# A change to a kernel

A Trainium2 kernel in raw Bass. Each change is traced through the code before it is run; then its result is given, and at the end why.

## The inputs

From the reference program:

~~~python
kernel_name = 'mk_adaln_d1_jaxref_r8_901e31'
~~~

The reference program's inputs, by name, type and shape:

~~~text
L0_attn_x: float32 [32, 256, 128]
L0_attn_Wq: float32 [128, 128]
L0_attn_bq: float32 [128]
L0_attn_Wk: float32 [128, 128]
L0_attn_bk: float32 [128]
L0_attn_Wv: float32 [128, 128]
L0_attn_bv: float32 [128]
L0_attn_temperature: float32 [16, 1, 1]
L0_ffn_w_gate: float32 [352, 128]
L0_ffn_w_up: float32 [352, 128]
L0_ffn_w_down: float32 [128, 352]
L0_c: float32 [32, 128]
L0_wmod: float32 [128, 768]
~~~

## The kernel

This version passes the check below. Parts that the changes do not touch are left out, as marked.

~~~python
from contextlib import ExitStack
import concourse.bass as bass
from concourse import mybir
from concourse.alu_op_type import AluOpType as ALU
F32 = mybir.dt.float32
F32R = mybir.dt.float32r
I32 = mybir.dt.int32
ACT = mybir.ActivationFunctionType
AX = mybir.AxisListType
NB, T, D = 32, 256, 128
H, DH = 16, 8
G, R = 4, 4
UNITS = 8
FF = 352
FT = [128, 128, FF - 256]
QB = 16
NW = 2 * 3 * D + FF
EPS = 1e-5
# ... lines 19 to 25 stand in the diff
def adaln_block(nc, x, wq, bq, wk, bk, wv, bv, temperature, w_gate, w_up, w_down, c, wmod, out):
    with ExitStack() as ctx:
        def sb(name, shape, dt=F32):
            return ctx.enter_context(nc.sbuf_tensor(name, shape, dt))
        def sem(name):
            return ctx.enter_context(nc.semaphore(name))
        split_dram = nc.dram_tensor("split_dram", (2, 2, 2, 128, T), F32, kind="Internal").ap()
        mod_dram = nc.dram_tensor("mod_dram", (NB, 4 * D), F32, kind="Internal").ap()
        ident = sb("ident", [128, 128])
        w_q = sb("w_q", [128, D])
        w_kv = sb("w_kv", [128, 2, D])
        b_q = sb("b_q", [128, 1])
        b_kv = sb("b_kv", [128, 2, D])
        temp = sb("temp", [128, 1])
        minus_half = sb("minus_half", [128, 2])
        c_rows = sb("c_rows", [NB, D])
# ... lines 42 to 53 left out
        wgu_T = sb("wgu_T", [128, 2, FF])
# ... lines 55 to 58 left out
        mv1, mv2 = sb("mv1", [128, 2, 2]), sb("mv2", [128, 2, 2])
        ve1, ve2 = sb("ve1", [128, 2]), sb("ve2", [128, 2])
        rstd1, rstd2 = sb("rstd1", [128, 2]), sb("rstd2", [128, 2])
        xn = sb("xn", [128, 2, D])
        hT = sb("hT", [128, T])
        kv = sb("kv", [128, 2, T])
        kv_hi = sb("kv_hi", [128, 2, T], F32R)
        kv_lo = sb("kv_lo", [128, 2, T], F32R)
        k_stack = [sb(f"k_stack{i}", [128, H, T], F32R) for i in range(2)]
        v_stack = [sb(f"v_stack{i}", [128, G, T], F32R) for i in range(2)]
        q_T = sb("q_T", [128, 4, 2, 128])
        q_z = [sb(f"q_z{i}", [128, 2, G, R, 32]) for i in range(2)]
        neg_max = sb("neg_max", [128, 2, H * 2])
        row_sum = sb("row_sum", [128, 2, H, 2])
        inv_sum = sb("inv_sum", [128, H, 2])
        probs = [sb(f"probs{i}", [128, H, 2, T]) for i in range(2)]
        gated = sb("gated", [128, 2, D])
        x1 = sb("x1", [128, 4, 2, D])
        h2_c = sb("h2_c", [128, 2, D])
        h2 = sb("h2", [128, 2 * D])
        h2_q, h2_mag = sb("h2_q", [128, 2 * D]), sb("h2_mag", [128, 2 * D])
        h2_am, h2_sc, h2_rs = (sb(f"h2_{n}", [128, 2 * D // QB]) for n in ("am", "sc", "rs"))
        h2_T = sb("h2_T", [128, T])
        tanh_g = sb("tanh_g", [128, 2, FF])
        silu_g = sb("silu_g", [128, 2, FF])
        hid = sb("hid", [128, 2 * FF])
        hid_q, hid_mag = sb("hid_q", [128, 2 * FF]), sb("hid_mag", [128, 2 * FF])
        hid_am, hid_sc, hid_rs = (sb(f"hid_{n}", [128, 2 * FF // QB]) for n in ("am", "sc", "rs"))
        hid_T = sb("hid_T", [128, 2, 3, 128])
        ffn_g = sb("ffn_g", [128, 2, D])
        out_t = sb("out_t", [128, 2, 2, D])
        score_ps = ctx.enter_context(nc.psum_tensor("score_ps", [128, 4, 2, T], F32))
        bank_x, bank_y, bank_g, bank_u = (
            ctx.enter_context(nc.psum_tensor(f"bank_{n}", [128, 512], F32)) for n in "xygu")
        weights_in = sem("weights_in")
        zeroed, ident_made, const_made, ff_rows_in = (
            sem(n) for n in ("zeroed", "ident_made", "const_made", "ff_rows_in"))
        pre_pe, pre_act, pre_dve, mod_stored = (
            sem(n) for n in ("pre_pe", "pre_act", "pre_dve", "mod_stored"))
        x_loaded = [sem(f"x_loaded{i}") for i in range(2)]
        mod_loaded = [sem(f"mod_loaded{i}") for i in range(2)]
        split_stored = [sem(f"split_stored{i}") for i in range(2)]
        stack_loaded = [sem(f"stack_loaded{i}") for i in range(2)]
        out_stored = [sem(f"out_stored{i}") for i in range(2)]
        stat_a, stat_b = sem("stat_a"), sem("stat_b")
        stat2_a, stat2_b = sem("stat2_a"), sem("stat2_b")
        ve1_made, rstd1_made = sem("ve1_made"), sem("rstd1_made")
        ve2_made, rstd2_made = sem("ve2_made"), sem("rstd2_made")
        xn_made, xT_made, hT_made = sem("xn_made"), sem("xT_made"), sem("hT_made")
        kv_ps_made, kv_made = sem("kv_ps_made"), sem("kv_made")
# ... lines 109 to 111 left out
        inv_made, qz_made, mixed = sem("inv_made"), sem("qz_made"), sem("mixed")
        gated_made, x1_made = sem("gated_made"), sem("x1_made")
        h2_c_made, h2_made = sem("h2_c_made"), sem("h2_made")
        h2_am_made, h2_sc_made, h2_rc_made, h2_rs_made, h2_y_made, h2_z_made, h2_mag_made = (
            sem(f"h2_{n}_made") for n in ("am", "sc", "rc", "rs", "y", "z", "mag"))
        h2_t_made, h2_r_made, h2_dq_made = (sem(f"h2_{n}_made") for n in ("t", "r", "dq"))
        h2T_ps_made, h2T_made = sem("h2T_ps_made"), sem("h2T_made")
        gate_ps_made, tanh_made, silu_made, hid_made = (
            [sem(f"{n}{a}") for a in range(2)] for n in ("gate_ps_made", "tanh_made", "silu_made", "hid_made"))
        hid_am_made, hid_sc_made, hid_rc_made, hid_rs_made, hid_y_made, hid_z_made, hid_mag_made = (
            sem(f"hid_{n}_made") for n in ("am", "sc", "rc", "rs", "y", "z", "mag"))
        hid_t_made, hid_r_made, hid_dq_made = (sem(f"hid_{n}_made") for n in ("t", "r", "dq"))
        hidT_ps_made, hidT_made = ([sem(f"{n}{a}") for a in range(2)] for n in ("hidT_ps_made", "hidT_made"))
# ... lines 125 to 127 left out
        down_made, ffn_g_made, out_made = sem("down_made"), sem("ffn_g_made"), sem("out_made")
        block = ctx.enter_context(nc.Block())
        def doing(k, lag):
            return not isinstance(k, int) or 0 <= k - lag < NB
        def wait_batches(eng, s, n, per=1):
            if isinstance(n, int):
                n = min(n, NB)
                if n <= 0:
                    return
            eng.wait_ge(s, n * per)
        def wait_apart(eng, *waits):
            for s, n in waits:
                if not isinstance(n, int) or n > 0:
                    eng.wait_ge(s, n)
                    eng.sem_inc(passed, 1)
        def dma_of(sems, b, copy, per=16):
            p = copy % 2
            if isinstance(b, int) and b < 0:
                return sems[p], 0
            return sems[p], (b - p) * (per // 2) + per
        def wait_dma(eng, sems, b, copy, per=16):
            s, n = dma_of(sems, b, copy, per)
            if not isinstance(n, int) or n > 0:
                eng.wait_ge(s, n)
# ... lines 152 to 159 left out
        def blocks16(t, n):
            return t.rearrange("p (n q) -> p n q", q=QB)
        def spread16(t, n):
            return t.unsqueeze(2).to_broadcast([128, n // QB, QB])
        def diagonal(v):
            full = v.rearrange("p g (r j) -> p g r j", r=R)[:, :, :, 0:DH]
            ap = [list(d) for d in full.ap]
            ap[2][0] += DH
            return bass.AP(tensor=full.tensor, offset=full.offset, ap=ap)
        @block.sync
        def _(sp):
            for dst, src in (
                (c_rows[:, :], c), (w_mod[:, :], wmod), (w_q[:, :], wq),
                (w_kv[:, 0, :], wk), (w_kv[:, 1, :], wv),
                (b_q[:, :], bq.rearrange("(f a) -> f a", a=1)),
                (b_kv[:, 0, :], bk.rearrange("(a f) -> a f", a=1).to_broadcast([128, D])),
                (b_kv[:, 1, :], bv.rearrange("(a f) -> a f", a=1).to_broadcast([128, D])),
            ):
                sp.dma_start(dst, src).then_inc(weights_in, 16)
            for h in range(H):
                sp.dma_start(temp[DH * h:DH * h + DH, :],
                             temperature[h, :, :].to_broadcast([DH, 1])).then_inc(weights_in, 16)
            sp.wait_ge(zeroed, 1)
            for i, w in enumerate((w_gate, w_up)):
                for t, n in enumerate(FT):
                    sp.dma_start(w_ff[0:n, (3 * i + t) * D:(3 * i + t + 1) * D],
                                 w[128 * t:128 * t + n, :]).then_inc(ff_rows_in, 16)
            sp.dma_start(w_ff[:, 6 * D:NW], w_down).then_inc(ff_rows_in, 16)
            def step(k, m):
                if doing(k, 0):
# ... lines 190 to 197 stand in the diff
                            .then_inc(mod_stored, 16)
                        sp.wait_ge(mod_stored, 16)
                    wait_apart(sp, (ffn_g_made, b - 3))
                    sp.dma_start(mod_bc[:, m2, :, :], mod_dram[bass.ds(b, 1), :].to_broadcast([128, 4 * D])
                                 .rearrange("p (n f) -> p n f", n=4)).then_inc(mod_loaded[m2 % 2], 16)
                b, p = k - 1, (m - 1) % 2
                if doing(k, 1):
                    wait_dma(sp, stack_loaded, b - 2, p, 20 * 16)
                    wait_batches(sp, hi_made, b + 1)
                    sp.dma_start(split_dram[p, 0].rearrange("w p n -> p w n"), kv_hi[:, :, :].bitcast(F32))\
                        .then_inc(split_stored[p], 16)
                    wait_batches(sp, lo_made, b + 1)
                    sp.dma_start(split_dram[p, 1].rearrange("w p n -> p w n"), kv_lo[:, :, :].bitcast(F32))\
                        .then_inc(split_stored[p], 16)
                    if isinstance(k, int) and b < 2:
                        sp.wait_ge(zeroed, 4)
                    wait_apart(sp, dma_of(split_stored, b, p, 32),
                               (scored, (b - 1) * UNITS))
                    for s in range(4):
                        k_half = split_dram[p, s // 2, 0].rearrange("(g r j) n -> r j g n", r=R, j=DH)
                        for r in range(R):
                            lo = 32 * s + DH * r
                            sp.dma_start(k_stack[p][lo:lo + DH, r:H:R, :].bitcast(F32), k_half[r])\
                                .then_inc(stack_loaded[p], 16)
# ... lines 222 to 229 stand in the diff
            steps(sp, step)
            for p in range(2):
                sp.wait_ge(out_stored[p], 16 * NB // 2)
        @block.gpsimd
        def _(pool):
            nc.gpsimd.memset(w_ff[:, :], 0.0).then_inc(zeroed, 1)
            nc.gpsimd.memset(ident[:, :], 0.0).then_inc(ident_made, 1)
            nc.gpsimd.memset(minus_half[:, :], -0.5).then_inc(const_made, 1)
            pool.wait_ge(ident_made, 1)
            nc.gpsimd.affine_select(out=ident[:, :], in_=ident[:, :], compare_op=ALU.not_equal, fill=1.0,
                                    base=0, pattern=[[-1, 128]], channel_multiplier=1).then_inc(ident_made, 1)
            nc.gpsimd.memset(k_stack[0][:, :, :].bitcast(F32), 0.0).then_inc(zeroed, 1)
            nc.gpsimd.memset(k_stack[1][:, :, :].bitcast(F32), 0.0).then_inc(zeroed, 1)
            nc.gpsimd.memset(q_z[0][:, :, :, :, :], 0.0).then_inc(const_made, 1)
            nc.gpsimd.memset(q_z[1][:, :, :, :, :], 0.0).then_inc(zeroed, 1)
            def rstd(b, mv, ve, rs, mv_made, made_ve, made, used):
                if isinstance(b, int) and b == 0:
                    pool.wait_ge(const_made, 2)
                wait_apart(pool, (mv_made, 2 * b + 2))
                nc.gpsimd.tensor_scalar(ve[:, :], mv[:, :, 1], 1.0, EPS, ALU.mult, ALU.add).then_inc(made_ve, 1)
                pool.wait_ge(made_ve, b + 1)
                wait_batches(pool, used, b, 2)
                nc.gpsimd.tensor_tensor(rs[:, :], ve[:, :], minus_half[:, :], ALU.pow).then_inc(made, 1)
            def fp4_finish(b, q, mag, sc, n, mag_made, t_made, r_made, dq_made):
                wait_batches(pool, mag_made, b + 1)
                nc.gpsimd.tensor_tensor(q[:, :], q[:, :], mag[:, :], ALU.add).then_inc(t_made, 1)
                pool.wait_ge(t_made, b + 1)
                nc.gpsimd.tensor_tensor(q[:, :], q[:, :], mag[:, :], ALU.subtract).then_inc(r_made, 1)
                pool.wait_ge(r_made, b + 1)
# ... lines 259 to 292 stand in the diff
                               dma_of(split_stored, b - 1, m - 2, 32))
                    nc.gpsimd.tensor_scalar(kv_hi[:, :, :], kv[:, :, :], 1.0, 0.0, ALU.mult, ALU.add)\
                        .then_inc(hi_made, 1)
# ... lines 296 to 308 stand in the diff
            act.wait_ge(pre_pe, 1)
            nc.scalar.activation(c_T[:, :], bank_x[:, 0:NB], ACT.Copy).then_inc(pre_act, 1)
            act.wait_ge(pre_act, 1)
            nc.scalar.activation(c_tanh[:, :], c_T[:, :], ACT.Tanh, scale=0.5).then_inc(pre_act, 1)
            def ff_weights():
                for i, bank in enumerate((bank_g, bank_x)):
                    act.wait_ge(ff_ps_made, 1 + i)
                    nc.scalar.activation(wgu_T[:, i, :], bank[:, 0:FF], ACT.Copy).then_inc(ff_T_made, 1)
                act.wait_ge(ff_ps_made, 3)
                nc.scalar.activation(wd_T[:, 0:2, :], bank_g[:, 0:2 * D].rearrange("p (t n) -> p t n", n=D),
                                     ACT.Copy, scale=0.5).then_inc(ff_T_made, 1)
                nc.scalar.activation(wd_T[0:FT[2], 2, :], bank_g[0:FT[2], 2 * D:3 * D], ACT.Copy, scale=0.5)\
                    .then_inc(ff_T_made, 1)
            def exps(k, m, u):
                b, p = k - 2, m % 2
                act.wait_ge(maxed, b * UNITS + u + 1)
                if u == 0:
                    wait_batches(act, mixed, b - 1)
                for i in range(4):
                    h, a, n = 2 * u + i // 2, i % 2, 4 * u + i
                    nc.scalar.activation(probs[p][:, h, a, :], score_ps[:, 2 * (u % 2) + i // 2, a, :], ACT.Exp,
# ... lines 330 to 336 stand in the diff
                                     ACT.Copy)
                nc.scalar.activation(hid_T[0:FT[2], a, 2, :], bank[0:FT[2], 256:384], ACT.Copy)\
                    .then_inc(hidT_made[a], 1)
            def step(k, m):
# ... lines 341 to 369 stand in the diff
            dve.wait_ge(pre_act, 2)
            nc.vector.scalar_tensor_tensor(out=silu_c[:, :], in0=c_tanh[:, :], scalar=1.0, in1=c_T[:, :],
                                           op0=ALU.add, op1=ALU.mult).then_inc(pre_dve, 1)
            dve.wait_ge(pre_dve, 1)
            nc.vector.tensor_scalar(silu_c[:, :], silu_c[:, :], 0.5, None, ALU.mult).then_inc(pre_dve, 1)
            dve.wait_ge(weights_in, 16 * (8 + H))
            nc.vector.tensor_scalar(b_kv[:, 0, :], b_kv[:, 0, :], temp[:, 0:1], None, ALU.mult).then_inc(pre_dve, 1)
            dve.wait_ge(pre_pe, 2)
            nc.vector.tensor_copy(mod_T[:, 0, :], bank_x[:, 0:NB]).then_inc(pre_dve, 1)
            nc.vector.tensor_scalar(mod_T[:, 1, :], bank_x[:, NB:2 * NB], 1.0, None, ALU.add).then_inc(pre_dve, 1)
            dve.wait_ge(pre_pe, 3)
            rows = bank_y[0:NB, 0:4 * D].rearrange("b (n f) -> b n f", n=4)
            nc.vector.tensor_scalar(mod_rows[:, 0:4:3, :], rows[:, 0:4:3, :], 0.0, 2.0, ALU.is_ge, ALU.mult)\
                .then_inc(pre_dve, 1)
            nc.vector.tensor_scalar(mod_tmp[:, 0:4:3, :].bitcast(I32), rows[:, 0:4:3, :].bitcast(I32),
                                    0x7FFFFFFF, None, ALU.bitwise_and).then_inc(pre_dve, 1)
            nc.vector.tensor_copy(mod_rows[:, 1, :], rows[:, 1, :]).then_inc(pre_dve, 1)
            nc.vector.tensor_scalar(mod_rows[:, 2, :], rows[:, 2, :], 1.0, None, ALU.add).then_inc(pre_dve, 1)
            dve.wait_ge(pre_dve, 9)
            nc.vector.tensor_scalar(mod_tmp[:, 0:4:3, :], mod_tmp[:, 0:4:3, :], 0.25, None, ALU.max)\
                .then_inc(pre_dve, 1)
            dve.wait_ge(pre_dve, 10)
            nc.vector.scalar_tensor_tensor(out=mod_rows[:, 0:4:3, :], in0=mod_rows[:, 0:4:3, :], scalar=-1.0,
                                           in1=mod_tmp[:, 0:4:3, :], op0=ALU.add, op1=ALU.mult)\
                .then_inc(pre_dve, 1)
            def fp4_scales(src, am, sc, rs, n, tiny, sems, at):
                nc.vector.tensor_reduce(am[:, :], blocks16(src[:, :], n), AX.X, ALU.max,
                                        apply_absolute_value=True).then_inc(sems[0], 1)
                dve.wait_ge(sems[0], at[0])
                nc.vector.tensor_scalar(sc[:, :], am[:, :], 1.0 / 6.0, tiny, ALU.mult, ALU.max)\
# ... lines 400 to 403 left out
                nc.vector.tensor_scalar(rs[:, :], rs[:, :], NUDGE, None, ALU.mult).then_inc(sems[3], 1)
            def fp4_magic(q, mag, z_made, z_at, mag_made):
# ... lines 406 to 408 left out
                nc.vector.tensor_scalar(mag[:, :], mag[:, :], 1.5, MAGIC, ALU.max, ALU.mult)\
                    .then_inc(mag_made, 1)
            def ff_weights():
# ... lines 412 to 414 left out
                nc.vector.tensor_tensor(blocks16(w_ff[:, :], NW), blocks16(w_ff[:, :], NW),
                                        spread16(w_rs[:, :], NW), ALU.mult).then_inc(ff_fp4, 1)
                dve.wait_ge(ff_fp4, 5)
                fp4_magic(w_ff, w_mag, ff_fp4, 6, ff_fp4)
                dve.wait_ge(ff_fp4, 7)
                nc.vector.tensor_tensor(w_ff[:, :], w_ff[:, :], w_mag[:, :], ALU.add).then_inc(ff_fp4, 1)
                dve.wait_ge(ff_fp4, 8)
                nc.vector.tensor_tensor(w_ff[:, :], w_ff[:, :], w_mag[:, :], ALU.subtract).then_inc(ff_fp4, 1)
                dve.wait_ge(ff_fp4, 9)
                nc.vector.tensor_tensor(blocks16(w_ff[:, :], NW), blocks16(w_ff[:, :], NW),
                                        spread16(w_sc[:, :], NW), ALU.mult).then_inc(ff_fp4, 1)
            def stats(src, st, mv, b, st_made, mv_made, ve_made):
                for a in range(2):
                    nc.vector.bn_stats(st[:, a, :], src[:, a, :]).then_inc(st_made, 1)
                wait_apart(dve, (st_made, 2 * b + 2),
                           (ve_made, b))
# ... lines 431 to 437 stand in the diff
                                               in1=gate[:, 0:FF], op0=ALU.add, op1=ALU.mult)\
                    .then_inc(silu_made[a], 1)
                dve.wait_ge(silu_made[a], b + 1)
# ... lines 441 to 462 stand in the diff
                        nc.vector.scalar_tensor_tensor(
                            out=h2_c[:, a, :], in0=x1[:, c4, a, :], scalar=mv2[:, a, 0:1],
                            in1=mod_bc[:, c4, 2, :], op0=ALU.subtract, op1=ALU.mult).then_inc(h2_c_made, 1)
                    dve.wait_ge(h2_c_made, 2 * b + 2)
                    wait_batches(dve, h2_y_made, b)
                    for a in range(2):
# ... lines 469 to 496 stand in the diff
                    wait_batches(dve, hid_dq_made, b)
                    fp4_scales(hid, hid_am, hid_sc, hid_rs, n, 2 * TINY,
                               [hid_am_made, hid_sc_made, hid_rc_made, hid_rs_made], [b + 1] * 4)
                    dve.wait_ge(hid_rs_made, b + 1)
# ... lines 501 to 507 stand in the diff
                    ps = bank_y[:, :].rearrange("p (a w n) -> p w a n", a=2, w=2)
                    nc.vector.scalar_tensor_tensor(
                        out=kv[:, 0, :].rearrange("p (a n) -> p a n", a=2), in0=ps[:, 0], scalar=temp[:, 0:1],
                        in1=b_kv[:, 0, :].unsqueeze(1).to_broadcast([128, 2, D]),
                        op0=ALU.mult, op1=ALU.add).then_inc(kv_made, 1)
# ... lines 513 to 526 stand in the diff
                        .then_inc(gated_made, 1)
                    dve.wait_ge(gated_made, b + 1)
                    wait_batches(dve, out_made, b - 3)
                    nc.vector.tensor_tensor(x1[:, c4, :, :], gated[:, :, :], x_in[:, c4, :, :], ALU.add)\
# ... lines 531 to 544 stand in the diff
                        nc.vector.tensor_reduce(
# ... lines 546 to 551 stand in the diff
        @block.tensor
        def _(pe):
            pe.wait_ge(weights_in, 16 * (8 + H))
            pe.wait_ge(ident_made, 2)
            nc.tensor.transpose(bank_x[:, 0:NB], c_rows[:, :], ident[0:NB, 0:NB]).then_inc(pre_pe, 1)
            pe.wait_ge(pre_dve, 2)
            nc.tensor.matmul(bank_x[:, 0:NB], w_mod[:, 0:D], silu_c[:, :], start=True, stop=True)
            nc.tensor.matmul(bank_x[:, NB:2 * NB], w_mod[:, D:2 * D], silu_c[:, :], start=True, stop=True)\
                .then_inc(pre_pe, 1)
            nc.tensor.matmul(bank_y[0:NB, :], silu_c[:, :], w_mod[:, 2 * D:6 * D], start=True, stop=True)\
                .then_inc(pre_pe, 1)
            def ff_weights():
                pe.wait_ge(ff_fp4, 10)
                for i, bank in enumerate((bank_g, bank_x)):
                    for t, n in enumerate(FT):
                        last = nc.tensor.transpose(bank[:, 128 * t:128 * t + n],
                                                   w_ff[0:n, (3 * i + t) * D:(3 * i + t + 1) * D],
                                                   ident[0:n, 0:n])
                    last.then_inc(ff_ps_made, 1)
                pe.wait_ge(ff_T_made, 1)
                for t, n in enumerate(FT):
                    last = nc.tensor.transpose(bank_g[0:n, 128 * t:128 * t + 128],
# ... lines 574 to 580 stand in the diff
                    lo = a * FF + 128 * t
# ... lines 582 to 598 stand in the diff
                    .then_inc(gate_ps_made[a], 1)
            def mix(k, m, half):
# ... lines 601 to 607 stand in the diff
                    for a in range(2):
                        for g in range(G):
                            last = nc.tensor.matmul(bank_g[32 * g:32 * g + 32, 0:T], q_z[p][:, a, g, r, :],
                                                    probs[p][:, R * g + r, a, :], start=(r == 0 and a == 0),
                                                    stop=(r == R - 1 and a == 1), skip_group_check=True)
# ... lines 613 to 667 stand in the diff
                            wait_dma(pe, stack_loaded, b, p, 20 * 16)
                        for i in range(4):
                            h, a = 2 * u + i // 2, i % 2
                            if a == 0:
                                n = 4 * (b * UNITS + u - 2) + 2 * (i // 2 + 1)
                                if not isinstance(n, int) or n > 0:
                                    pe.wait_ge(exped, n)
                            last = nc.tensor.matmul(score_ps[:, 2 * (u % 2) + i // 2, a, :],
# ... lines 676 to 681 stand in the diff
_INS = ["L0_attn_x", "L0_attn_Wq", "L0_attn_bq", "L0_attn_Wk", "L0_attn_bk", "L0_attn_Wv", "L0_attn_bv",
        "L0_attn_temperature", "L0_ffn_w_gate", "L0_ffn_w_up", "L0_ffn_w_down", "L0_c", "L0_wmod"]
def kernel(**inputs):
    import numpy as _np
    import concourse.bacc as _bacc
    from concourse.bass_utils import run_bass_kernel_spmd as _run
    nc = _bacc.Bacc("TRN2", target_bir_lowering=False, num_devices=1)
    arrays, args = {}, []
    for name in _INS:
        a = _np.ascontiguousarray(inputs[name])
        arrays[f"in_{name}_dram"] = a
        args.append(nc.dram_tensor(f"in_{name}_dram", a.shape, mybir.dt.from_np(a.dtype),
                                   kind="ExternalInput").ap())
    out = nc.dram_tensor("out_0_dram", (NB, T, D), F32, kind="ExternalOutput").ap()
    adaln_block(nc, *args, out)
    r = _run(nc, [arrays], core_ids=[0])
    return r.results[0]["out_0_dram"]
~~~

## The check

Each version is built for the chip and then run in the instruction-level simulator with its race detector on. The run must end, and the outputs must be finite and agree with the reference within bounds. A version can fail by a data race, a semaphore race, a deadlock, NaN or inf, wrong values, a read of memory that it has not written, or a refusal by the build. The simulator fills memory that was never written with NaN and refuses most reads of bytes that still belong to an earlier tile.

## Change 1, to the kernel above

~~~diff
--- before.py
+++ after.py
@@ -19,7 +19,7 @@
 TINY = 1e-12
 NUDGE = 1.0 - 2.0 ** -22
 MAGIC = 2.0 ** 22
-STAGES = 7
+STAGES = 8
 LOOP_FROM, UNROLL = STAGES - 1, 4
 LOOP_TO = LOOP_FROM + (NB - LOOP_FROM) // UNROLL * UNROLL
 STEPS = NB + STAGES - 1
@@ -190,8 +190,8 @@
                     wait_apart(sp, (x1_made, k - 3), (xn_made, 2 * (k - 3)))
                     sp.dma_start(x_in[:, m, :, :], x[bass.ds(k, 1)].rearrange(
                         "b (p a) f -> (b p) a f", a=2)).then_inc(x_loaded[m % 2], 16)
-                b, m2 = k - 2, (m - 2) % 4
-                if doing(k, 2):
+                b, m2 = k - 3, (m - 3) % 4
+                if doing(k, 3):
                     if isinstance(k, int) and b == 0:
                         sp.wait_ge(pre_dve, 11)
                         sp.dma_start(mod_dram, mod_rows[:, :, :].rearrange("b n f -> b (n f)"))\
@@ -222,8 +222,8 @@
                         sp.dma_start(v_stack[p][32 * s:32 * s + 32, :, :].bitcast(F32),
                                      split_dram[p, s % 2, 1].rearrange("(g q) n -> q g n", g=G))\
                             .then_inc(stack_loaded[p], 16)
-                b, p = k - 6, (m - 6) % 2
-                if doing(k, 6):
+                b, p = k - 7, (m - 7) % 2
+                if doing(k, 7):
                     wait_apart(sp, (out_made, b + 1))
                     sp.dma_start(out[bass.ds(b, 1)].rearrange("b (p a) f -> (b p) a f", a=2),
                                  out_t[:, p, :, :]).then_inc(out_stored[p], 16)
@@ -259,34 +259,8 @@
                 nc.gpsimd.tensor_tensor(blocks16(q[:, :], n), blocks16(q[:, :], n), spread16(sc[:, :], n),
                                         ALU.mult).then_inc(dq_made, 1)
             def step(k, m):
-                if doing(k, 6):
-                    b = k - 6
-                    wait_batches(pool, ffn_g_made, b + 1)
-                    wait_dma(pool, out_stored, b - 2, m)
-                    nc.gpsimd.tensor_tensor(out_t[:, m % 2, :, :], ffn_g[:, :, :], x1[:, (m - 6) % 4, :, :],
-                                            ALU.add).then_inc(out_made, 1)
                 if doing(k, 4):
-                    b = k - 4
-                    wait_batches(pool, h2_rs_made, b + 1)
-                    wait_batches(pool, h2T_ps_made, b)
-                    n = 2 * D
-                    nc.gpsimd.tensor_tensor(blocks16(h2_q[:, :], n), blocks16(h2[:, :], n),
-                                            spread16(h2_rs[:, :], n), ALU.mult).then_inc(h2_y_made, 1)
-                if doing(k, 3):
-                    b, p = k - 3, (m - 3) % 2
-                    wait_batches(pool, inv_made, b + 1)
-                    wait_batches(pool, mixed, b - 1)
-                    if isinstance(b, int) and b < 2:
-                        pool.wait_ge(zeroed, 4)
-                    for a in range(2):
-                        dst = q_z[p][:, a, :, :, :].rearrange("p g r j -> p g (r j)")
-                        dst = diagonal(dst)
-                        nc.gpsimd.tensor_tensor(
-                            dst, q_T[:, (m - 3) % 4, a, :].rearrange("p (g r j) -> p g r j", g=G, r=R),
-                            inv_sum[:, :, a].rearrange("p (g r) -> p g r", g=G).unsqueeze(3)
-                            .to_broadcast([128, G, R, DH]), ALU.mult).then_inc(qz_made, 1)
-                if doing(k, 4):
-                    fp4_finish(k - 4, h2_q, h2_mag, h2_sc, 2 * D, h2_mag_made, h2_t_made, h2_r_made, h2_dq_made)
+                    rstd(k - 4, mv2, ve2, rstd2, stat2_b, ve2_made, rstd2_made, h2_made)
                 if doing(k, 1):
                     b = k - 1
                     wait_apart(pool, (kv_made, 2 * b + 2),
@@ -296,13 +270,36 @@
                     pool.wait_ge(hi_made, b + 1)
                     nc.gpsimd.tensor_tensor(kv_lo[:, :, :], kv[:, :, :], kv_hi[:, :, :].bitcast(F32), ALU.subtract)\
                         .then_inc(lo_made, 1)
-                if doing(k, 5):
-                    fp4_finish(k - 5, hid_q, hid_mag, hid_sc, 2 * FF, hid_mag_made, hid_t_made, hid_r_made,
+                if doing(k, 6):
+                    fp4_finish(k - 6, hid_q, hid_mag, hid_sc, 2 * FF, hid_mag_made, hid_t_made, hid_r_made,
                                hid_dq_made)
-                if doing(k, 3):
-                    rstd(k - 3, mv2, ve2, rstd2, stat2_b, ve2_made, rstd2_made, h2_made)
+                if doing(k, 7):
+                    b = k - 7
+                    wait_batches(pool, ffn_g_made, b + 1)
+                    wait_dma(pool, out_stored, b - 2, m - 7)
+                    nc.gpsimd.tensor_tensor(out_t[:, (m - 7) % 2, :, :], ffn_g[:, :, :], x1[:, (m - 7) % 4, :, :],
+                                            ALU.add).then_inc(out_made, 1)
                 if doing(k, 0):
                     rstd(k, mv1, ve1, rstd1, stat_b, ve1_made, rstd1_made, xn_made)
+                if doing(k, 3):
+                    b, p = k - 3, (m - 3) % 2
+                    wait_batches(pool, inv_made, b + 1)
+                    wait_batches(pool, mixed, b - 1)
+                    if isinstance(b, int) and b < 2:
+                        pool.wait_ge(zeroed, 4)
+                    for a in range(2):
+                        dst = diagonal(q_z[p][:, a, :, :, :].rearrange("p g r j -> p g (r j)"))
+                        nc.gpsimd.tensor_tensor(
+                            dst, q_T[:, (m - 3) % 4, a, :].rearrange("p (g r j) -> p g r j", g=G, r=R),
+                            inv_sum[:, :, a].rearrange("p (g r) -> p g r", g=G).unsqueeze(3)
+                            .to_broadcast([128, G, R, DH]), ALU.mult).then_inc(qz_made, 1)
+                if doing(k, 4):
+                    b, n = k - 4, 2 * D
+                    wait_batches(pool, h2_rs_made, b + 1)
+                    wait_batches(pool, h2T_ps_made, b)
+                    nc.gpsimd.tensor_tensor(blocks16(h2_q[:, :], n), blocks16(h2[:, :], n),
+                                            spread16(h2_rs[:, :], n), ALU.mult).then_inc(h2_y_made, 1)
+                    fp4_finish(b, h2_q, h2_mag, h2_sc, n, h2_mag_made, h2_t_made, h2_r_made, h2_dq_made)
             steps(pool, step)
         @block.scalar
         def _(act):
@@ -330,7 +327,7 @@
                                          bias=neg_max[:, p, n:n + 1],
                                          accum_out=row_sum[:, p, h, a:a + 1]).then_inc(exped, 1)
             def hidT_copy(k, a, bank):
-                b = k - 5
+                b = k - 6
                 wait_batches(act, hidT_ps_made[a], b + 1)
                 wait_batches(act, down_made, b)
                 nc.scalar.activation(hid_T[:, a, 0:2, :], bank[:, 0:256].rearrange("p (t n) -> p t n", n=128),
@@ -341,29 +338,29 @@
                 for u in range(UNITS):
                     if doing(k, 2):
                         exps(k, m, u)
-                    if u == 2 and doing(k, 1):
+                    if u == 0 and doing(k, 1):
                         b = k - 1
                         wait_batches(act, qT_ps_made, b + 1)
                         wait_batches(act, qz_made, b - 3, 2)
                         nc.scalar.activation(q_T[:, (m - 1) % 4, :, :],
                                              bank_u[:, 0:T].rearrange("p (a n) -> p a n", a=2),
                                              ACT.Identity, bias=b_q[:, 0:1]).then_inc(qT_made, 1)
-                    if u == 4 and doing(k, 4):
-                        b = k - 4
+                    if u == 0 and doing(k, 5):
+                        b = k - 5
                         wait_batches(act, h2T_ps_made, b + 1)
                         wait_batches(act, gate_ps_made[1], b)
-                        nc.scalar.activation(h2_T[:, :], bank_y[:, 0:T], ACT.Copy).then_inc(h2T_made, 1)
-                    if u in (5, 6) and doing(k, 4):
-                        a, b = u - 5, k - 4
+                        nc.scalar.activation(h2_T[:, :], bank_g[:, 0:T], ACT.Copy).then_inc(h2T_made, 1)
+                    if u in (2, 3) and doing(k, 5):
+                        a, b = u - 2, k - 5
                         wait_batches(act, gate_ps_made[a], b + 1)
                         wait_batches(act, silu_made[a], b)
                         nc.scalar.activation(tanh_g[:, a, :], (bank_x, bank_g)[a][:, 0:FF], ACT.Tanh,
                                              scale=0.5).then_inc(tanh_made[a], 1)
+                    if u == 5 and doing(k, 6):
+                        hidT_copy(k, 0, bank_x)
+                        hidT_copy(k, 1, bank_u)
                 if isinstance(k, int) and k == 1:
                     ff_weights()
-                if doing(k, 5):
-                    hidT_copy(k, 0, bank_x)
-                    hidT_copy(k, 1, bank_u)
             steps(act, step)
         @block.vector
         def _(dve):
@@ -431,7 +428,7 @@
                 for a in range(2):
                     nc.vector.bn_aggr(mv[:, a, :], st[:, a, :]).then_inc(mv_made, 1)
             def silu_up(k, a):
-                b = k - 4
+                b = k - 5
                 gate, up = ((bank_x, bank_u), (bank_g, bank_y))[a]
                 wait_batches(dve, tanh_made[a], b + 1)
                 nc.vector.scalar_tensor_tensor(out=silu_g[:, a, :], in0=tanh_g[:, a, :], scalar=1.0,
@@ -441,22 +438,22 @@
                 nc.vector.tensor_tensor(hid[:, a * FF:(a + 1) * FF], silu_g[:, a, :], up[:, 0:FF], ALU.mult)\
                     .then_inc(hid_made[a], 1)
             def tasks(k, m, u):
-                if u == 0 and doing(k, 6):
-                    b, c4 = k - 6, (m - 6) % 4
+                if u == 1 and doing(k, 7):
+                    b, c4 = k - 7, (m - 7) % 4
                     wait_batches(dve, down_made, b + 1)
                     wait_batches(dve, out_made, b)
                     nc.vector.tensor_tensor(
-                        ffn_g[:, :, :], bank_g[:, 0:2 * D].rearrange("p (a n) -> p a n", a=2),
+                        ffn_g[:, :, :], bank_x[:, 0:2 * D].rearrange("p (a n) -> p a n", a=2),
                         mod_bc[:, c4, 3, :].unsqueeze(1).to_broadcast([128, 2, D]), ALU.mult)\
                         .then_inc(ffn_g_made, 1)
-                if u == 0 and doing(k, 1):
-                    b, c4 = k - 1, (m - 1) % 4
+                if u == 5 and doing(k, 0):
+                    b, c4 = k, m
                     wait_batches(dve, rstd1_made, b + 1)
                     wait_batches(dve, xT_made, b)
                     for a in range(2):
                         nc.vector.tensor_scalar(xn[:, a, :], x_in[:, c4, a, :], mv1[:, a, 0:1], rstd1[:, a:a + 1],
                                                 ALU.subtract, ALU.mult).then_inc(xn_made, 1)
-                if u == 0 and doing(k, 4):
+                if u == 2 and doing(k, 4):
                     b, c4 = k - 4, (m - 4) % 4
                     wait_batches(dve, rstd2_made, b + 1)
                     for a in range(2):
@@ -469,28 +466,28 @@
                         nc.vector.scalar_tensor_tensor(
                             out=h2[:, a * D:(a + 1) * D], in0=h2_c[:, a, :], scalar=rstd2[:, a:a + 1],
                             in1=mod_bc[:, c4, 1, :], op0=ALU.mult, op1=ALU.add).then_inc(h2_made, 1)
-                if u == 1 and doing(k, 4):
+                if u == 4 and doing(k, 4):
                     b = k - 4
                     dve.wait_ge(h2_made, 2 * b + 2)
                     wait_batches(dve, h2_dq_made, b)
                     fp4_scales(h2, h2_am, h2_sc, h2_rs, 2 * D, TINY,
                                [h2_am_made, h2_sc_made, h2_rc_made, h2_rs_made], [b + 1] * 4)
-                if u == 2 and doing(k, 1):
-                    b = k - 1
+                if u == 7 and doing(k, 0):
+                    b = k
                     wait_batches(dve, xT_made, b + 1)
                     wait_batches(dve, qT_ps_made, b)
                     nc.vector.tensor_scalar(hT[:, :], bank_y[:, 0:T], mod_T[:, 1, bass.ds(b, 1)],
                                             mod_T[:, 0, bass.ds(b, 1)], ALU.mult, ALU.add).then_inc(hT_made, 1)
-                if u == 2 and doing(k, 3):
+                if u == 3 and doing(k, 3):
                     b, p = k - 3, (m - 3) % 2
                     wait_batches(dve, exped, b + 1, 4 * UNITS)
                     wait_batches(dve, qz_made, b, 2)
                     nc.vector.reciprocal(inv_sum[:, :, :], row_sum[:, p, :, :]).then_inc(inv_made, 1)
-                if u == 2 and doing(k, 4):
+                if u == 6 and doing(k, 4):
                     b = k - 4
                     wait_batches(dve, h2_y_made, b + 1)
                     fp4_magic(h2_q, h2_mag, h2_z_made, b + 1, h2_mag_made)
-                if u == 3 and doing(k, 5):
+                if u == 6 and doing(k, 5):
                     b, n = k - 5, 2 * FF
                     dve.wait_ge(hid_made[1], b + 1)
                     dve.wait_ge(hid_made[0], b + 1)
@@ -501,7 +498,7 @@
                     wait_batches(dve, hidT_ps_made[1], b)
                     nc.vector.tensor_tensor(blocks16(hid_q[:, :], n), blocks16(hid[:, :], n),
                                             spread16(hid_rs[:, :], n), ALU.mult).then_inc(hid_y_made, 1)
-                if u == 3 and doing(k, 1):
+                if u == 1 and doing(k, 1):
                     b = k - 1
                     wait_batches(dve, kv_ps_made, b + 1)
                     wait_batches(dve, lo_made, b)
@@ -513,14 +510,14 @@
                     nc.vector.tensor_tensor(
                         kv[:, 1, :].rearrange("p (a n) -> p a n", a=2), ps[:, 1],
                         b_kv[:, 1, :].unsqueeze(1).to_broadcast([128, 2, D]), ALU.add).then_inc(kv_made, 1)
-                if u == 4 and doing(k, 5):
+                if u == 7 and doing(k, 5):
                     b = k - 5
                     dve.wait_ge(hid_y_made, b + 1)
                     fp4_magic(hid_q, hid_mag, hid_z_made, b + 1, hid_mag_made)
-                if u == 5 and doing(k, 3):
-                    b, c4 = k - 3, (m - 3) % 4
+                if u == 0 and doing(k, 4):
+                    b, c4 = k - 4, (m - 4) % 4
                     wait_batches(dve, mixed, b + 1)
-                    wait_dma(dve, mod_loaded, b, m - 3)
+                    wait_dma(dve, mod_loaded, b, m - 4)
                     nc.vector.tensor_tensor(
                         gated[:, :, :], bank_g[:, 0:2 * D].rearrange("p (a n) -> p a n", a=2),
                         mod_bc[:, c4, 0, :].unsqueeze(1).to_broadcast([128, 2, D]), ALU.mult)\
@@ -531,14 +528,13 @@
                         .then_inc(x1_made, 1)
                     dve.wait_ge(x1_made, b + 1)
                     stats(x1[:, c4], stats2, mv2, b, stat2_a, stat2_b, ve2_made)
-                if u == 5 and doing(k, 0):
+                if u == 3 and doing(k, 0):
                     wait_dma(dve, x_loaded, k, m)
                     stats(x_in[:, m], stats1, mv1, k, stat_a, stat_b, ve1_made)
-                if u in (6, 7) and doing(k, 4):
-                    silu_up(k, u - 6)
+                if u in (4, 5) and doing(k, 5):
+                    silu_up(k, u - 4)
             def step(k, m):
                 for u in range(UNITS):
-                    tasks(k, m, u)
                     if doing(k, 2):
                         b, p = k - 2, m % 2
                         dve.wait_ge(scored, b * UNITS + u + 1)
@@ -546,6 +542,7 @@
                             neg_max[:, p, 4 * u:4 * u + 4],
                             score_ps[:, 2 * (u % 2):2 * (u % 2) + 2, :, :].rearrange("p b a n -> p (b a) n"),
                             AX.X, ALU.max, negate=True).then_inc(maxed, 1)
+                    tasks(k, m, u)
                 if isinstance(k, int) and k == 1:
                     ff_weights()
             steps(dve, step)
@@ -574,7 +571,7 @@
                                                w_ff[:, 6 * D + 128 * t:6 * D + 128 * t + n], ident[:, :])
                 last.then_inc(ff_ps_made, 1)
             def hid_transposes(k, a, bank, read):
-                b = k - 5
+                b = k - 6
                 wait_batches(pe, hid_dq_made, b + 1)
                 wait_batches(pe, read, b + 2)
                 for t, n in enumerate(FT):
@@ -582,17 +579,16 @@
                     last = nc.tensor.transpose(bank[0:n, 128 * t:128 * t + 128], hid_q[:, lo:lo + n], ident[:, :])
                 last.then_inc(hidT_ps_made[a], 1)
             def gate_up(k, a):
-                b = k - 4
+                b = k - 5
                 gate, up = ((bank_x, bank_u), (bank_g, bank_y))[a]
                 if a == 0:
                     wait_batches(pe, h2T_made, b + 1)
-                    wait_batches(pe, hidT_made[0], b - 1)
-                    wait_batches(pe, hidT_made[1], b - 1)
+                    wait_batches(pe, ffn_g_made, k - 6)
                     wait_batches(pe, qT_made, k)
                     if isinstance(b, int) and b == 0:
                         pe.wait_ge(ff_T_made, 4)
                 else:
-                    wait_batches(pe, gated_made, b + 2)
+                    wait_batches(pe, kv_made, k, 2)
                 rows = h2_T[:, 128 * a:128 * a + 128]
                 nc.tensor.matmul(gate[:, 0:FF], rows, wgu_T[:, 0, :], start=True, stop=True)
                 nc.tensor.matmul(up[:, 0:FF], rows, wgu_T[:, 1, :], start=True, stop=True)\
@@ -601,7 +597,7 @@
                 b, p = k - 3, (m - 3) % 2
                 if half == 0:
                     wait_batches(pe, qz_made, b + 1, 2)
-                    wait_batches(pe, ffn_g_made, k - 5)
+                    wait_batches(pe, silu_made[1], k - 4)
                     if isinstance(b, int) and b == 0:
                         pe.wait_ge(ff_T_made, 4)
                 for r in (2 * half, 2 * half + 1):
@@ -613,55 +609,50 @@
                 if half == 1:
                     last.then_inc(mixed, 1)
             def tasks(k, m, u):
-                if u == 0 and doing(k, 6):
-                    b = k - 6
+                if u == 0 and doing(k, 7):
+                    b = k - 7
                     wait_batches(pe, hidT_made[0], b + 1)
                     wait_batches(pe, hidT_made[1], b + 1)
-                    wait_batches(pe, silu_made[1], b + 2)
                     for a in range(2):
                         for t, n in enumerate(FT):
-                            last = nc.tensor.matmul(bank_g[:, a * D:(a + 1) * D], hid_T[0:n, a, t, :],
+                            last = nc.tensor.matmul(bank_x[:, a * D:(a + 1) * D], hid_T[0:n, a, t, :],
                                                     wd_T[0:n, t, :], start=(t == 0), stop=(t == 2))
                     last.then_inc(down_made, 1)
-                if u == 1 and doing(k, 1):
-                    b = k - 1
-                    wait_batches(pe, xn_made, b + 1, 2)
-                    wait_batches(pe, hid_made[1], k - 4)
-                    if isinstance(b, int) and b == 0:
-                        pe.wait_ge(pre_dve, 9)
-                    for a in range(2):
-                        last = nc.tensor.transpose(bank_y[:, a * 128:(a + 1) * 128], xn[:, a, :], ident[:, :])
-                    last.then_inc(xT_made, 1)
-                if u == 2 and doing(k, 1):
+                if u == 0 and doing(k, 1):
                     b = k - 1
                     wait_batches(pe, hT_made, b + 1)
                     for a in range(2):
                         last = nc.tensor.matmul(bank_y[:, a * 2 * D:(a + 1) * 2 * D], hT[:, a * 128:(a + 1) * 128],
                                                 w_kv[:, :, :].rearrange("p w n -> p (w n)"), start=True, stop=True)
                     last.then_inc(kv_ps_made, 1)
-                    wait_batches(pe, hidT_made[1], k - 5)
+                    wait_batches(pe, hidT_made[1], k - 6)
                     nc.tensor.matmul(bank_u[:, 0:T], w_q[:, :], hT[:, :], start=True, stop=True)\
                         .then_inc(qT_ps_made, 1)
-                if u in (3, 4) and doing(k, 3):
-                    mix(k, m, u - 3)
-                if u == 4 and doing(k, 4):
-                    b = k - 4
+                if u == 1 and doing(k, 5):
+                    b = k - 5
                     wait_batches(pe, h2_dq_made, b + 1)
-                    wait_batches(pe, kv_made, k, 2)
-                    for a in range(2):
-                        last = nc.tensor.transpose(bank_y[:, a * 128:(a + 1) * 128], h2_q[:, a * D:(a + 1) * D],
+                    wait_batches(pe, gated_made, k - 3)
+                    for a in range(2):
+                        last = nc.tensor.transpose(bank_g[:, a * 128:(a + 1) * 128], h2_q[:, a * D:(a + 1) * D],
                                                    ident[:, :])
                     last.then_inc(h2T_ps_made, 1)
-                if u == 5 and doing(k, 4):
-                    gate_up(k, 0)
-                if u == 6 and doing(k, 4):
-                    gate_up(k, 1)
-                if u == 7 and doing(k, 5):
+                if u in (2, 3) and doing(k, 5):
+                    gate_up(k, u - 2)
+                if u == 5 and doing(k, 6):
                     hid_transposes(k, 0, bank_x, silu_made[0])
                     hid_transposes(k, 1, bank_u, hid_made[0])
+                if u == 6 and doing(k, 0):
+                    wait_batches(pe, xn_made, k + 1, 2)
+                    wait_batches(pe, hid_made[1], k - 4)
+                    if isinstance(k, int) and k == 0:
+                        pe.wait_ge(pre_dve, 9)
+                    for a in range(2):
+                        last = nc.tensor.transpose(bank_y[:, a * 128:(a + 1) * 128], xn[:, a, :], ident[:, :])
+                    last.then_inc(xT_made, 1)
+                if u in (6, 7) and doing(k, 3):
+                    mix(k, m, u - 6)
             def step(k, m):
                 for u in range(UNITS):
-                    tasks(k, m, u)
                     if doing(k, 2):
                         b, p = k - 2, m % 2
                         if u == 0:
@@ -676,6 +667,7 @@
                                                     k_stack[p][:, h, 128 * a:128 * a + 128],
                                                     v_stack[p][:, h // R, :], start=True, stop=True)
                         last.then_inc(scored, 1)
+                    tasks(k, m, u)
                 if isinstance(k, int) and k == 1:
                     ff_weights()
             steps(pe, step)
~~~

### Trace

1. Hunks in order.
 - `STAGES` 7→8, so `LOOP_FROM`=7, `LOOP_TO`=7+24=31, `STEPS`=39.
 - SP: `mod_bc` load at lag 3; `out_t` store at lag 7.
 - Pool: reordered; rstd2 at lag 4, hid `fp4_finish` at 6, `out_t` add at 7.
 - ACT: `hidT_copy` at lag 6 in u5; `q_T` copy in u0; `h2_T` read from `bank_g`, lag 5, u0; tanh in u2/u3.
 - DVE: score max before tasks; ffn_g lag 7 from `bank_x`; xn/hT lag 0; gated lag 4; silu lag 5; hid scales u6.
 - PE: scores before tasks; down into `bank_x` lag 7; h2 transposes into `bank_g` lag 5; gate_up lag 5 with new waits; hid transposes lag 6 u5; xn transpose lag 0 u6; mix u6/u7 waits `silu_made[1]`.

2. Slots. The `steps` body is left out; `x_in[:, m]` together with `(m - 3) % 4` needs m = k mod 4. `x1` batch k-4 is written in step k after `wait_batches(dve, out_made, b - 3)`, count k-7, so batch k-8 (same slot) has been consumed. `mod_bc` batch b reuses the slot of b-4 after `(ffn_g_made, b - 3)`. `q_T` waits `qz_made` for batch b-4. All three rotations hold at four slots.

3. DMA semaphores. Can `mod_loaded[0]` for batch 2 (SP k=5) be in flight while DVE still waits for batch 0? SP at k=5 first waits `x1_made` ≥ 2, and x1 of batch 0 follows DVE's `wait_dma(dve, mod_loaded, ...)`. In general x1_made ≥ b+2 precedes load b+2. At the tail (k=32 to 34) no x load exists, but `ffn_g_made` ≥ k-6 is incremented in DVE step k, u1, after gated of batch k-4. `out_stored` is held by Pool's `wait_dma(pool, out_stored, b - 2, m - 7)`; for b=0 and 1 in the loop it gives 0, a legal value.

4. Does any engine wait in a circle in a middle step, k=20?
 - DVE u0 gated needs mixed from step 19. PE u1 h2 transposes need `gated_made` 17, DVE u0. ACT u0 waits for PE u1, whose scores need no exp of this step.
 - PE u2 needs h2T (ACT u0), qT (ACT u0) and ffn_g 14 (DVE u1). PE u3 needs kv_made 40 (DVE u1).
 - PE u5 needs hid_dq 15 (Pool, before its out add), silu_made[0] 16 and hid_made[0] 16 (DVE u4).
 - PE u6 needs xn_made 42 (DVE u5, fed by Pool rstd1 after DVE u3), silu_made[1] 16 (DVE u5) and qz (Pool, after inv in DVE u3).
 - DVE u6 needs hidT_ps 15 (PE u5), and DVE u7 needs xT (PE u6).
 Each PE task waits only on DVE tasks of the same or a lower u; scores for u need exps of u-2. The order is acyclic.

5. `bank_y`: kv(k-1) u0, up1(k-5) u3, xT(k) u6. Up1 waits `kv_made` 2k, xT waits `hid_made[1]` k-4, and next kv waits `hT_made`. At k=0 `pre_dve` 9 covers the preamble reads. Each handover has its line.

6. `bank_u`: q(k-1) u0, up0(k-5) u2, hidT1(k-6) u5. The waits are `hidT_made[1]` k-6, `qT_made` k and `hid_made[0]` b+2 = k-4. At k=6 the first is 0, but PE passed `hid_made[1]` ≥ 1 in step 5, u6, later on DVE's strict FIFO than the hid a=0 read. For k ≥ 33 no q exists; down(k-7) waits `hidT_made[1]` k-6 before up0. Sound, tail included.

7. `bank_g`: h2T(k-5) u1, gate1(k-5) u3, mix(k-3) u6/u7, read by gated in the next step. At k=4 there is no h2T: does mix(1) overwrite mix(0) before gated(0) reads it? Mix waits qz_made 4, Pool waits inv_made 2, and DVE issues that at step 4 u3, after `dve.wait_ge(gated_made, b + 1)` at u0. Ordered transitively. Later steps have `gated_made` k-3, and `silu_made[1]` k-4 covers gate1. Nothing else writes `bank_g` between the mix halves, so their accumulation bits survive.

8. `bank_x`: down(k-7) u0, read by DVE ffn_g u1; gate0(k-5) u2, read by tanh and silu; hidT0(k-6) u5, read by ACT; then down again. PE waits for `ffn_g_made` itself in one place only: `wait_batches(pe, ffn_g_made, k - 6)`, inside `gate_up`, called under `doing(k, 5)`. In steps 7 to 36 gate0 stands between down and the transposes, so the wait covers both.

9. The tail, k=37. `doing(37, 7)` is true (batch 30), `doing(37, 6)` is true (batch 31), and `doing(37, 5)` is false (batch 32). PE therefore issues down(30) into `bank_x[:, 0:256]` with `down_made` 31, then at u5 the transposes of batch 31 into `bank_x[:, 0:384]`, with no gate_up between. Their waits are `hid_dq_made` ≥ 32 and `silu_made[0]` ≥ min(33, 32) = 32.

10. Does either wait imply ffn_g(30), `ffn_g_made` 31? Silu(31) ran in DVE step 36, earlier. `hid_dq_made` 32 comes from Pool step 37, whose `fp4_finish(k - 6, ...)` waits `hid_mag_made` 32, set in DVE step 36 u7. Pool's wait for ffn_g_made 31 stands after it, in the `doing(k, 7)` block. Pool's preceding out(29) gives only `ffn_g_made` 30. ACT's `down_made` wait concerns `hid_T`, and ACT's copy comes after the transposes. PE has no scores, kv, xT or mix at k=37.

11. So DVE's read of `bank_x[:, 0:256]` and PE's write of the same bytes are unordered. The Trainium skill's PSUM page says the hardware does not arbitrate a TensorE write against a VectorE read of one bank and quadrant; software must order them. In the replaced code down used `bank_g`, while hid transposes used `bank_x` and `bank_u`, so this pair is new.

12. At k=38 down(31) waits `hidT_made[0]` 32 and no later transpose follows, so k=37 is the single exposed step. Pool's three or so passes over 704 elements may delay the transposes past the read in time, leaving the values right; the missing ordering remains for the race detector.

13. Weighing: no cycle, slot error or semaphore race was found in the printed lines. The one fault is the unordered read and write of `bank_x` at k=37, present on every schedule as a missing order. The forecast is a data race, with a pass only if the detector judges by time alone.

Verdict before the run: it fails with a data race (chance of passing: 10 in 100).

### Result

The version failed with a data race.

~~~text
PsumBankConflict: PSUM bank conflict (core 0): PE WRITE(bank_x) and the earlier DVE READ(bank_x) both use PSUM bank 4, partitions 0-31, and nothing orders them: the earlier instruction is DVE instruction #1492 and engine PE is only synchronized with DVE instructions through #1491.
Prior Instruction I-3514 : DVE TensorTensor wait:S[out_made]>=30 out=[dt.float32@ffn_g_set:[[256, 128], [1, 256]]] in=[dt.float32@bank_x_set:[[512, 128], [1, 256]], dt.float32@mod_bc_set+1408:[[2048, 128], [0, 2], [1, 128]]] op=AluOpType.mult  update:S[ffn_g_made]++1
Current Instruction I-5279 :  PE Matmult wait:S[silu_made0]>=32 out=[dt.float32@bank_x_set:[[512, 128], [1, 128]]] in=[dt.float32@ident_set:[[128, 128], [1, 128]], dt.float32@hid_q_set:[[704, 128], [1, 128]]] start_tensor_calc=True stop_tensor_calc=True is_transpose=True tile_size=(128, 128) tile_position=(0, 0) 
~~~

## Trying a fix

Steps 8 to 10 hold. The earlier DVE instruction #1492 is ffn_g(30), the `bank_x` read with `out_made` ≥ 30. The PE transpose with `silu_made0` ≥ 32 writes batch 31's columns at k=37, synchronized only through #1491. The repair here makes the transposes themselves wait for `ffn_g_made` ≥ k-6.

~~~diff
--- before.py
+++ after.py
@@ -640,4 +640,5 @@
                     gate_up(k, u - 2)
                 if u == 5 and doing(k, 6):
+                    wait_batches(pe, ffn_g_made, k - 6)
                     hid_transposes(k, 0, bank_x, silu_made[0])
                     hid_transposes(k, 1, bank_u, hid_made[0])
~~~

At k=37 PE now waits for `ffn_g_made` 31, exactly the DVE read of down(30). That read needs only down from PE u0 and `out_made` 30 from Pool step 36, so no circle forms. At k=6 the count is 0 and is skipped; in steps 7 to 36 it repeats the wait in `gate_up`. Tail reuses of `bank_g` and `bank_y` are covered through `h2_dq_made`, whose magic pass follows silu on DVE. A race in the left-out lines remains the risk. Chance of passing: 88 in 100.

The patched version passed the check.

The run confirms that the added wait on `ffn_g_made` closes the reported pair, and the check found no fault left behind it; the patched version was not run on a chip. The patch cures the fault and keeps the whole change. In steps 7 to 36 it only repeats the count that `gate_up` has already waited for, so it orders nothing new there.

## Why change 1 failed

The deciding rule is on the Trainium skill's PSUM page: nothing arbitrates between a TensorE write and a VectorE read of one bank and quadrant. Before the change `down` used `bank_g`, so the transposes into `bank_x` needed no wait on `ffn_g_made`.

A chip has the same missing order. An overlap would raise `PSUM_COLLISION` and could spoil the read, and a late read would get transposed data.

The trace in hindsight. The forecast was right, and steps 9 to 11 decided it.

Step 12 goes too far in "k=37 is the single exposed step". At k=38 `down` batch 31 also writes `bank_x`, waiting only for `hidT_made[0]` and `hidT_made[1]` >= 32. ACT's copies behind those wait `hidT_ps_made` and `down_made` 31, and none of them implies `ffn_g_made` 31. That later write is thus unordered with the same read. The added wait stands earlier on PE's queue and covers it too.

Step 5 goes too far in "Each handover has its line". PE waits for `hid_made[1]` only before the `xn` transposes, which end at k=31. In steps 33 to 36 the next `up` write into `bank_y` follows DVE's read of the previous one through `h2_dq_made`, because the h2 magic pass comes after that read on DVE. The order holds, but no line of its own gives it.

Step 2's slot rotation rests on the left-out `steps` body. The patched version passed, which supports the forecast that no cycle or semaphore race stood elsewhere.

To carry over. When a pipelined kernel moves a PSUM result to another bank, list that bank's writers step by step through the drain. Check that each wait releasing the bank still executes once the stage holding it has ended, or that another wait on the writing engine implies the same order.
